# A change to a kernel

A Trainium2 kernel in raw Bass. Each change is traced through the code before it is run; then its result is given, and at the end why.

## The inputs

From the reference program:

~~~python
kernel_name = 'mk_prb_d1_jaxref_r8_18aa20'
~~~

The reference program's inputs, by name, type and shape:

~~~text
L0_attn_x: float32 [2, 1024, 256]
L0_attn_wq_down: float32 [256, 192]
L0_attn_wq_nope: float32 [192, 2048]
L0_attn_wq_rope: float32 [192, 1024]
L0_attn_wkv_down: float32 [256, 64]
L0_attn_wv_up: float32 [64, 3072]
L0_attn_wk_nope: float32 [64, 2048]
L0_attn_wk_rope: float32 [64, 1024]
L0_attn_wo: float32 [3072, 256]
L0_ffn_gate_w: float32 [32, 256]
L0_ffn_w_gate_proj: float32 [32, 96, 256]
L0_ffn_w_up_proj: float32 [32, 96, 256]
L0_ffn_w_down_proj: float32 [32, 256, 96]
~~~

## The kernel

This version passes the check below. Parts that the changes do not touch are left out, as marked.

~~~python
import numpy as np
import concourse.bass as bass
import concourse.mybir as mybir
from contextlib import ExitStack
F32 = mybir.dt.float32
F32R = mybir.dt.float32r
BF16 = mybir.dt.bfloat16
ALU = mybir.AluOpType
ACT = mybir.ActivationFunctionType
AXX = mybir.AxisListType.X
B, T, C = 2, 1024, 256
N = B * T
H, DN, DR = 16, 128, 64
D = DN + DR
QR, KVR = 192, 64
E, I, TOPK = 32, 96, 8
P = 128
NT = N // P
CH = 512
NCH = N // CH
TPC = CH // P
PAIRS = H // 2
SCALE = 1.0 / D ** 0.5
EPS = 1e-5
MASKED = -float(2 ** 120)
IT = E * I // P
PAIRSWAP = [x ^ 1 for x in range(32)]
def ge(engine, semaphore, value):
    if not isinstance(value, int) or value > 0:
        engine.wait_ge(semaphore, value)
def tensors(nc, ctx, specs):
    return [ctx.enter_context(nc.sbuf_tensor(name, shape, dt)) for name, shape, dt in specs]
def fold_nope(nc, raw_a, out):
    qn = raw_a[:, 0:512].rearrange("p (e n) -> p e n", e=2)
    kn = raw_a[:, 512:640].rearrange("p (e n) -> p e n", e=2)
    for part in range(2):
        for at, e in ((0, 1), (64, 0)):
            mm = nc.tensor.matmul(out[:, part * P + at:part * P + at + 64], qn[:, e, part * P:(part + 1) * P],
                                  kn[:, e, :], start=True, stop=True)
    return mm
def prepare(nc, d, keep):
    ctx = ExitStack()
    with ctx:
        ident = keep["ident"]
        x, xn, wl, wkg, stats, mv, var, std, rinv, tmp = tensors(nc, ctx, [
            ("x", [P, NT, C], F32), ("xn", [P, NT, C], F32),
            ("wl", [P, 2, 3 * P], F32), ("wkg", [P, 2, KVR + E], F32),
            ("stats", [P, NT, 6], F32), ("mv", [P, NT, 2], F32), ("var", [P, NT], F32), ("std", [P, NT], F32),
            ("rinv", [P, NT], F32), ("rtmp", [P, NT], F32)])
        xT, = tensors(nc, ctx, [("xT", [P, 2, N], F32)])
        ps_t = [[ctx.enter_context(nc.psum_tensor(f"ps_t{h}{k}", [P, CH], F32)) for k in range(2)] for h in range(2)]
        ps_l = [ctx.enter_context(nc.psum_tensor(f"ps_l{k}", [P, CH], F32)) for k in range(3)]
# ... lines 53 to 58 stand in the diff
        latent_ready, natural_ready = sem("latent_ready"), sem("natural_ready")
        hi_copied, lo_done, ahead_loaded, xT_stored = sem("hi_copied"), sem("lo_done"), sem("ahead_loaded"), sem("xT_stored")
        block = ctx.enter_context(nc.Block())
        xv = d["x"].rearrange("(n p) c -> p n c", p=P)
        @block.sync
        def _(sp):
            for g in range(NCH):
                sp.dma_start(x[:, g * TPC:(g + 1) * TPC, :], xv[:, g * TPC:(g + 1) * TPC, :]).then_inc(x_loaded[g], 16)
# ... lines 67 to 73 stand in the diff
            sp.dma_start(keep["raw_b"][:, :], d["b"][0]).then_inc(ahead_loaded, 16)
            for g in range(NCH):
                sp.wait_ge(xT_ready, 2 * (g + 1))
# ... lines 77 to 80 left out
        def _(dve):
            def normalise(g):
                tiles = range(g * TPC, (g + 1) * TPC)
                q = slice(g * TPC, (g + 1) * TPC)
# ... lines 85 to 87 left out
                dve.wait_ge(stats_done, TPC * (g + 1))
                for t in tiles:
                    nc.vector.bn_aggr(mv[:, t, :], stats[:, t, :]).then_inc(aggregated, 1)
                dve.wait_ge(aggregated, TPC * (g + 1))
                nc.vector.tensor_scalar(var[:, q], mv[:, q, 1], EPS, None, ALU.add).then_inc(norm_step, 1)
# ... lines 93 to 99 left out
                nc.vector.tensor_scalar(tmp[:, q], tmp[:, q], -0.5, 1.5, ALU.mult, ALU.add).then_inc(norm_step, 1)
# ... lines 101 to 103 left out
                for t in tiles:
                    nc.vector.tensor_scalar(xn[:, t, :], x[:, t, :], mv[:, t, 0:1], rinv[:, t:t + 1],
                                            ALU.subtract, ALU.mult).then_inc(normed, 1)
            def low_parts(g):
# ... lines 108 to 110 left out
                for count, lo, ps, hi in (
# ... lines 112 to 117 left out
                    nc.vector.tensor_tensor(lo, ps, hi.bitcast(F32), ALU.subtract).then_inc(lo_done, 1)
# ... lines 119 to 138 left out
        def _(act):
            act.dma_start(ident[:, :], d["ident"]).then_inc(ident_loaded, 16)
            def root(g):
                act.wait_ge(norm_step, 6 * g + 1)
                nc.scalar.activation(std[:, g * TPC:(g + 1) * TPC], var[:, g * TPC:(g + 1) * TPC], ACT.Sqrt).then_inc(std_done, 1)
            def take_xT(g):
                act.wait_ge(transposed, 2 * TPC * (g + 1))
                for k in range(2):
                    nc.scalar.activation(xT[:, k, g * CH:(g + 1) * CH], ps_t[g % 2][k][:, :], ACT.Copy).then_inc(xT_ready, 1)
# ... lines 148 to 151 left out
            for g in range(NCH):
# ... lines 153 to 173 left out
                nat = ps_n[:, 0:TPC * (KVR + E)].rearrange("p (t n) -> p t n", t=TPC)
                nc.scalar.activation(keep["kvn"][:, g * TPC:(g + 1) * TPC, :], nat[:, :, 0:KVR], ACT.Copy).then_inc(hi_copied, 1)
                nc.scalar.activation(keep["logits"][:, g * TPC:(g + 1) * TPC, :], nat[:, :, KVR:KVR + E], ACT.Copy).then_inc(hi_copied, 1)
        @block.tensor
        def _(pe):
            pe.wait_ge(ident_loaded, 16)
            def turn(g):
                ge(pe, xT_ready, 2 * (g - 1))
                for j in range(TPC):
                    t = g * TPC + j
                    pe.wait_ge(normed, t + 1)
# ... lines 185 to 191 stand in the diff
                    turn(g + 1)
                pe.wait_ge(xT_ready, 2 * (g + 1))
                for m, lows in ((2, 3), (0, 4), (1, 5)):
                    ge(pe, lo_done, 5 * (g - 1) + lows if g else 0)
                    ge(pe, hi_copied, 7 * (g - 1) + lows if g else 0)
# ... lines 197 to 202 stand in the diff
                        mm = nc.tensor.matmul(ps_n[:, j * (KVR + E):(j + 1) * (KVR + E)], xT[:, k, (g * TPC + j) * P:(g * TPC + j + 1) * P],
                                              wkg[:, k, :], start=k == 0, stop=k == 1)
                mm.then_inc(natural_ready, 1)
                if g == 1:
# ... lines 207 to 209 left out
                    fold_nope(nc, keep["raw_a"], ps_t[0][0]).then_inc(folded, 1)
ROUND = 1024
UNITS = ROUND // CH
SLOTS = 3
UP_AT, DOWN_AT, TW = C, 2 * C, 3 * C
TURN_EXPERTS = SLOTS * P // I
assert TURN_EXPERTS * I == SLOTS * P and IT % SLOTS == 0
def load_routing(sp, d, to, slot, turn, loaded):
    for expert in range(slot * P // I, (slot * P + P - 1) // I + 1):
        first, end = max(0, expert * I - slot * P), min(P, (expert + 1) * I - slot * P)
        source = d["wT"][bass.ds(turn * TURN_EXPERTS + expert, 1), :].broadcast_to([end - first, ROUND])
# ... lines 221 to 227 stand in the diff
    for b in range(B):
        for name in STAGE:
            if (name in ("B", "WA") and b) or (first and b == 0 and name in ("Lp", "Yp0", "Yp1")):
                continue
            if last and (name == "WA" or (b and name in PROLOGUE)):
# ... lines 233 to 235 left out
FIRST, LATER, LAST = misc_order(first=True), misc_order(), misc_order(last=True)
AFTER_FIRST = len(PROLOGUE) + len(FIRST)
# ... lines 238 to 253 left out
def misc_predecessor(i, b, name):
    if b is None:
        at = PROLOGUE.index(name) - 2
        return (0, None, PROLOGUE[at]) if at >= 0 else None
    if isinstance(i, int) and i == 0:
        at = FIRST.index((b, name)) - 2
        return (0, *FIRST[at]) if at >= 0 else (0, None, PROLOGUE[at])
    at = (LAST if isinstance(i, int) and i == PAIRS - 1 else LATER).index((b, name)) - 2
# ... lines 262 to 276 left out
def pieces():
    got = [(e, t, 0, (t + 1) * P) for e in range(2) for t in range(TPC)]
    for t in range(TPC, 2 * TPC):
        for e in range(2):
            got += [(e, t, 0, CH), (e, t, CH, (t + 1) * P - CH)]
    return got
PIECES = pieces()
NP = len(PIECES)
# ... lines 285 to 290 stand in the diff
U = 2 * STEPS
TURNS = {1: (0, 1), 4: (2, 3)}
def is_first(i):
    return isinstance(i, int) and i == 0
def is_last(i, b=None):
    return isinstance(i, int) and i == PAIRS - 1 and b in (None, B - 1)
def attend(nc, d, keep):
    ctx = ExitStack()
    with ctx:
        khi, klo, kvn = keep["khi"], keep["klo"], keep["kvn"]
        qhi, qlo = ([[ctx.enter_context(nc.sbuf_tensor(f"q{w}{b}{e}", [P, T], F32R)) for e in range(2)] for b in range(B)]
# ... lines 302 to 304 left out
        rest, shifted, top, total = tensors(nc, ctx, [
            ("rest", [P, NT, E], F32), ("shifted", [P, NT, E], F32), ("top", [P, NT, 8], F32), ("total", [P, NT], F32)])
        logits, w2 = keep["logits"], keep["w2"]
# ... lines 308 to 316 left out
        bank = lambda name: ctx.enter_context(nc.psum_tensor(name, [P, CH], F32))
# ... lines 318 to 321 left out
        sem = lambda name: ctx.enter_context(nc.semaphore(name))
        a_loaded, b_loaded = sem("a_loaded"), sem("b_loaded")
        route_step, route_exp = sem("route_step"), sem("route_exp")
        scores_ready, exp_done, pv_done = sem("scores_ready"), sem("exp_done"), sem("pv_done")
        misc_ready = sem("misc_ready")
        piece_ready, piece_max, halves_joined = sem("piece_ready"), sem("piece_max"), sem("halves_joined")
        shift0_done, shift1_done = sem("shift0_done"), sem("shift1_done")
        a_split, b_split = keep["a_split"], sem("b_split")
        w_transposed, w_rows, w_stored = sem("w_transposed"), sem("w_rows"), sem("w_stored")
        rope_in, rope_sin, rope_sum = sem("rope_in"), sem("rope_sin"), sem("rope_sum")
        hi_done, latent_lo, rope_lo = sem("hi_done"), sem("latent_lo"), sem("rope_lo")
        sum_pool, sum_dve = sem("sum_pool"), sem("sum_dve")
        o_copied, rec_done, on_done, ohi_done, olo_done, y_added = (sem("o_copied"), sem("rec_done"), sem("on_done"),
# ... lines 335 to 388 left out
        def _(pe):
# ... lines 390 to 398 left out
            def fold_b(i, b):
# ... lines 400 to 402 left out
                def products(out):
                    for e in range(2):
                        for h in range(2):
                            mm = nc.tensor.matmul(out[64 * e:64 * e + 64, 0:C], vt[:, e, h, :], wo[:, e, h, :], start=h == 0, stop=h == 1)
                    return mm
                side(i, b, "B", products)
            def project(i, b, name, p, to_b):
# ... lines 410 to 418 left out
                def products(out):
                    for n, (w, x) in enumerate(passes):
                        mm = nc.tensor.matmul(out[:, :], w, x, start=n == 0, stop=n == len(passes) - 1)
                    return mm
                side(i, b, name, products)
            def piece(s, n, b):
                e, t, k0, keys = PIECES[n]
                ge(pe, piece_max, s * NP + n - 1)
                if n == 0:
                    pe.wait_ge(hi_done, s * 12 + 8)
                if n == 8:
                    pe.wait_ge(hi_done, s * 12 + 12)
                out = ps_m[n % 2]
                diagonal = k0 + keys == (t + 1) * P
                mm = nc.tensor.matmul(out[:, 0:keys], qhi[b][e][:, t * P:(t + 1) * P], khi[b][e][:, k0:k0 + keys],
                                      start=True, stop=not diagonal)
                if diagonal:
                    mm = nc.tensor.matmul(out[:, keys - P:keys], mask16[:, :], ident16[:, :], start=False, stop=True)
                mm.then_inc(piece_ready, 1)
# ... lines 438 to 444 stand in the diff
                if k == 0:
                    pe.wait_ge(shift0_done, s * 8 + 8)
                if k == TPC:
                    pe.wait_ge(shift1_done, s * 8 + 8)
                ge(pe, exp_done, u - 2)
# ... lines 450 to 467 left out
            def turn_weights(chunks):
                pe.wait_ge(route_step, 2 * NT + 6)
                pe.wait_ge(piece_max, B * PAIRS * NP)
                for g in chunks:
                    ge(pe, w_rows, g - 1)
                    for j in range(TPC):
                        mm = nc.tensor.transpose(ps_m[g % 2][0:E, j * P:(j + 1) * P], w2[:, g * TPC + j, :], ident[:, :])
                    mm.then_inc(w_transposed, 1)
            def row_sums(i, b, name, s, c):
                for e in range(2):
                    pe.wait_ge(*sums(s, c, 7 if c else 3, e))
                def products(out):
                    for e in range(2):
                        mm = nc.tensor.matmul(out[64 * e:64 * e + 64, :], ones[:, 0:64], first[:, c, e, :], start=True, stop=True)
# ... lines 482 to 492 left out
            def body(i):
                for b in range(B):
                    s = i * 2 + b
                    earlier = b == 1 or not is_first(i)
                    p = i + 1 if b else i
                    for k in range(STEPS):
                        def side_work(half):
                            for name in SIDE.get((k, half), ()):
# ... lines 501 to 505 left out
                                elif name == "Lp":
                                    if earlier:
                                        row_sums(i, b, name, s - 1, 1)
                                elif name == "L0":
                                    row_sums(i, b, name, s, 0)
                                elif name[:2] == "Yp":
                                    if earlier:
                                        project_out(i, b, name, s - 1, 1, int(name[2]))
                                elif name[0] == "Y":
                                    project_out(i, b, name, s, 0, int(name[1]))
# ... lines 516 to 521 stand in the diff
                        maxima(0)
                        side_work(0)
                        scores(s, b, k, 1)
                        maxima(1)
                        if k:
                            values(s, b, k - 1)
                        elif earlier:
                            values(s - 1, 1 - b, STEPS - 1)
                        maxima(2)
                        side_work(1)
                        maxima(3)
                        if is_last(i, b) and k in TURNS:
# ... lines 534 to 540 stand in the diff
            values(s, 1, STEPS - 1)
            n = BEFORE_LAST + len(LAST)
            for e in range(2):
                pe.wait_ge(*sums(s, 1, 7, e))
            pe.wait_ge(y_added, s * 4 + 2)
            for e in range(2):
                mm = nc.tensor.matmul(ps_x[n % 2][64 * e:64 * e + 64, :], ones[:, 0:64], first[:, 1, e, :], start=True, stop=True)
            mm.then_inc(misc_ready, 1)
# ... lines 549 to 555 left out
        def _(act):
# ... lines 557 to 571 left out
            def first_free(i, b, c):
                if c == 0:
                    if b == 1:
                        act.wait_ge(misc_ready, misc(i, 0, "L0")[0] + 1)
                    elif not is_first(i):
                        act.wait_ge(misc_ready, misc(i, 0, "QR0")[0] - 2)
                elif b == 1 or not is_first(i):
                    act.wait_ge(misc_ready, misc(i, b, "Lp")[0] + 1)
            def latent_hi(i, b, c, to_b):
# ... lines 581 to 583 left out
                nc.scalar.activation(qhi[to_b][1][0:64, cs], ps_x[x][0:64, :], ACT.Copy).then_inc(hi_done, 1)
                nc.scalar.activation(qhi[to_b][0][64:P, cs], ps_x[x][64:P, :], ACT.Copy).then_inc(hi_done, 1)
            def rope_hi(s, c, to_b):
                cs = slice(c * CH, (c + 1) * CH)
                for g, to in ((2 * c, qhi), (2 * c + 1, khi)):
                    act.wait_ge(rope_sum, s * 4 + g + 1)
                    nc.scalar.activation(to[to_b][0][0:64, cs], t1[0:64, g, :], ACT.Copy).then_inc(hi_done, 1)
                    nc.scalar.activation(to[to_b][1][64:P, cs], t1[64:P, g, :], ACT.Copy).then_inc(hi_done, 1)
            def shift_matrix(s, c):
                if c == 0:
                    act.wait_ge(piece_max, s * NP + 8)
# ... lines 595 to 612 left out
            def body(i):
                for b in range(B):
                    s = i * 2 + b
                    earlier = b == 1 or not is_first(i)
                    for k in range(STEPS):
                        if k in (0, TPC):
                            first_free(i, b, k // TPC)
                        exponent(s, k, 0)
                        if k == 3 and not is_last(i, b):
                            latent_hi(i, b, 0, 1 - b)
# ... lines 623 to 629 stand in the diff
                                latent_hi(i, b, 1, 1 - b)
                                rope_hi(s + 1, 0, 1 - b)
                            if earlier:
                                last = misc(i, 0, "Y1")[0] if b else misc(i, 0, "QR0")[0] - 1
# ... lines 634 to 636 left out
                        if k == 5 and not is_last(i, b):
                            rope_hi(s + 1, 1, 1 - b)
                        if k == 7:
                            out_hi(s, 0, misc(i, b, "Yp1")[0] if earlier else None)
                        if k == 8 and not is_last(i, b):
                            shift_matrix(s + 1, 0)
                        if is_last(i, b) and k - 1 in TURNS:
                            for g in TURNS[k - 1]:
                                act.wait_ge(rope_lo, 8 * B * PAIRS)
                                act.wait_ge(w_transposed, g + 1)
                                nc.scalar.activation(wst[:, g * CH:(g + 1) * CH], ps_m[g % 2][0:E, :], ACT.Copy).then_inc(w_rows, 1)
                        if is_last(i, b) and k in (6, 7):
                            act.wait_ge(keep["xT_loaded"], 16)
                            nc.scalar.activation(keep["xhi"][k - 6][:, 0:ROUND], keep["xtf"][:, k - 6, :], ACT.Copy).then_inc(keep["x_hi"], 1)
# ... lines 651 to 663 stand in the diff
            copy_out(s, 1)
            out_hi(s, 1, BEFORE_LAST + len(LAST) - 1)
        @block.vector
        def _(dve):
            def rope_products(i, b, name, g, s):
                n, x = misc(i, b, name)
                c = g // 2
                ge(dve, rope_lo, (s - 1) * 8 + 2 * g + 2)
# ... lines 672 to 674 left out
            def latent_low(i, b, c, s, to_b):
                _, x = misc(i, b, f"QL{c}")
                cs = slice(c * CH, (c + 1) * CH)
                dve.wait_ge(hi_done, s * 12 + 2 * c + 2)
                nc.vector.tensor_tensor(qlo[to_b][1][0:64, cs], ps_x[x][0:64, :], qhi[to_b][1][0:64, cs].bitcast(F32),
                                        ALU.subtract).then_inc(latent_lo, 1)
                nc.vector.tensor_tensor(qlo[to_b][0][64:P, cs], ps_x[x][64:P, :], qhi[to_b][0][64:P, cs].bitcast(F32),
                                        ALU.subtract).then_inc(latent_lo, 1)
            def split_a(i, b, p):
# ... lines 684 to 689 left out
                nc.vector.tensor_tensor(rlo[:, :], raw_a[:, 640:1024], rhi[:, :].bitcast(F32), ALU.subtract).then_inc(a_split, 1)
                nc.vector.tensor_tensor(llo[:, :], ps_x[x][:, 0:256], lhi[:, :].bitcast(F32), ALU.subtract).then_inc(a_split, 1)
            def split_b(i, b):
# ... lines 693 to 696 left out
                nc.vector.tensor_tensor(blo[:, :], ps_x[x][:, 0:256], bhi[:, :].bitcast(F32), ALU.subtract).then_inc(b_split, 1)
            def join_halves(s):
                dve.wait_ge(piece_max, s * NP + NP)
                ge(dve, shift1_done, s * 8)
                nc.vector.tensor_tensor(nm1c[:, :], nm1[:, 0, :], nm1[:, 1, :], ALU.min).then_inc(halves_joined, 1)
            def maximum(s, n):
                e, t, k0, keys = PIECES[n]
                dve.wait_ge(piece_ready, s * NP + n + 1)
                if n == 0:
                    ge(dve, shift0_done, s * 8)
                if n == 8:
                    ge(dve, halves_joined, s)
                col = e * TPC + t % TPC
                to = nm0[:, col:col + 1] if t < TPC else nm1[:, int(k0 > 0), col:col + 1]
                nc.vector.tensor_reduce(out=to, in_=ps_m[n % 2][:, 0:keys], axis=AXX, op=ALU.max, negate=True).then_inc(piece_max, 1)
            def add_probs(s, k):
# ... lines 713 to 718 left out
                nc.vector.tensor_tensor(first[:, c, 0, off:], first[:, c, 0, off:], probs(k, 0), ALU.add).then_inc(sum_dve, 1)
            def normalise(n, x, s, c):
# ... lines 721 to 725 left out
                ge(dve, olo_done, s * 2 + c)
                nc.vector.tensor_tensor(on[:, :], oe[:, :], rec[:, :], ALU.mult).then_inc(on_done, 1)
            def add_out(n, x, s, b, c, m):
                dve.wait_ge(misc_ready, n + 1)
                ge(dve, y_added, s * 4 + 2 * c + m - 4)
                at = slice(b * T + c * CH, b * T + (c + 1) * CH)
                nc.vector.tensor_tensor(yacc[:, m, at], yacc[:, m, at], ps_x[x][:, :], ALU.add).then_inc(y_added, 1)
            def rope(i, b, c, s):
                for g, name in ((2 * c, f"QR{c}"), (2 * c + 1, f"KR{c}")):
                    rope_products(i, b, name, g, s)
            def body(i):
                for b in range(B):
# ... lines 738 to 744 stand in the diff
                        if k == 2 and earlier:
                            normalise(*misc(i, b, "Lp"), s - 1, 1)
                        if k in (3, 4) and not is_last(i, b):
# ... lines 748 to 756 stand in the diff
                                if k in (5, 6) and earlier:
                                    add_out(*misc(i, b, f"Yp{k - 5}"), s - 1, 1 - b, 1, k - 5)
                                if k == 7 and b == 0 and not is_last(i):
# ... lines 760 to 777 stand in the diff
                dve.wait_ge(route_step, 2 * NT + 2)
                dve.wait_ge(route_exp, 1)
                nc.vector.tensor_tensor(rest[:, :, :], rest[:, :, :], shifted[:, :, :], ALU.mult).then_inc(route_step, 1)
                dve.wait_ge(route_step, 2 * NT + 3)
                nc.vector.tensor_reduce(out=total[:, :], in_=rest[:, :, :], axis=AXX, op=ALU.add).then_inc(route_step, 1)
                dve.wait_ge(route_step, 2 * NT + 4)
                nc.vector.reciprocal(total[:, :], total[:, :]).then_inc(route_step, 1)
                dve.wait_ge(route_step, 2 * NT + 5)
                nc.vector.tensor_tensor(w2[:, :, :], rest[:, :, :], total[:, :].rearrange("p (n o) -> p n o", o=1).broadcast_to([P, NT, E]),
# ... lines 787 to 795 stand in the diff
            n = BEFORE_LAST + len(LAST)
            normalise(n, n % 2, s, 1)
            for m in range(2):
                add_out(n + 1 + m, (n + 1 + m) % 2, s, 1, 1, m)
        @block.gpsimd
        def _(pool):
            def rope_sum_of(s, g):
                c = g // 2
                pool.wait_ge(rope_in, s * 8 + 2 * g + 2)
                nc.gpsimd.tensor_tensor(sh[:, g, :], sh[:, g, :], sinv[:, c * CH:(c + 1) * CH], ALU.mult).then_inc(rope_sin, 1)
                pool.wait_ge(rope_sin, s * 4 + g + 1)
                nc.gpsimd.tensor_tensor(t1[:, g, :], t1[:, g, :], sh[:, g, :], ALU.add).then_inc(rope_sum, 1)
            def rope_low(s, g, to_b, before):
                c = g // 2
                cs = slice(c * CH, (c + 1) * CH)
                hi, lo = (khi, klo) if g % 2 else (qhi, qlo)
                pool.wait_ge(*before)
                pool.wait_ge(rope_sum, s * 4 + g + 1)
                pool.wait_ge(hi_done, s * 12 + 4 + 2 * (g + 1))
                for e, rows in ((0, slice(0, 64)), (1, slice(64, P))):
                    ge(pool, rope_lo, s * 8 + 2 * g + e)
                    nc.gpsimd.tensor_tensor(lo[to_b][e][rows, cs], t1[rows, g, :], hi[to_b][e][rows, cs].bitcast(F32),
                                            ALU.subtract).then_inc(rope_lo, 1)
                pool.wait_ge(rope_lo, s * 8 + 2 * g + 2)
            def add_probs(s, k):
# ... lines 821 to 826 left out
                nc.gpsimd.tensor_tensor(first[:, c, 1, off:], first[:, c, 1, off:], probs(k, 1), ALU.add).then_inc(sum_pool, 1)
            def out_low(s, c):
                pool.wait_ge(ohi_done, s * 2 + c + 1)
                nc.gpsimd.tensor_tensor(olo[:, :], on[:, :], ohi[:, :].bitcast(F32), ALU.subtract).then_inc(olo_done, 1)
            def body(i):
                for b in range(B):
                    s = i * 2 + b
                    earlier = b == 1 or not is_first(i)
# ... lines 835 to 843 left out
                    for k in range(TPC + 1, STEPS):
# ... lines 845 to 848 left out
                        else:
                            before = sums(s, 1, k - TPC, 1)
                        if is_last(i, b) and k in (8, 9):
                            pool.wait_ge(keep["x_hi"], k - 7)
                            nc.gpsimd.tensor_tensor(keep["xlo"][k - 8][:, 0:ROUND], keep["xtf"][:, k - 8, :],
                                                    keep["xhi"][k - 8][:, 0:ROUND].bitcast(F32), ALU.subtract).then_inc(keep["x_lo"], 1)
                        if is_last(i, b) and k == 10:
                            pool.wait_ge(keep["expert_hi"], 1)
                            nc.gpsimd.tensor_tensor(keep["wlo"][0], keep["raw"][0], keep["whi"][0].bitcast(F32),
# ... lines 858 to 867 stand in the diff
    ctx = ExitStack()
    with ctx:
        yacc, w2, ident = keep["yacc"], keep["w2"], keep["ident"]
        xtf, xhi, xlo = (keep[name] for name in ("xtf", "xhi", "xlo"))
        raw, whi, wlo, routing = (list(keep[name]) for name in ("raw", "whi", "wlo", "routing"))
        for held, name, width, dt in ((raw, "raw", TW, F32), (whi, "whi", TW, F32R), (wlo, "wlo", TW, F32R),
                                      (routing, "routing", ROUND, F32)):
            for q in range(len(held), SLOTS):
                held.append(ctx.enter_context(nc.sbuf_tensor(f"{name}{q}", [P, width], dt))[:, :])
        xres, yout = tensors(nc, ctx, [
            ("xres", [P, NT, C], F32), ("yout", [P, NT, C], F32)])
        gs, hf, hh, hl = tensors(nc, ctx, [
# ... lines 880 to 886 stand in the diff
        x_hi, x_lo, expert_hi, expert_lo = (keep[n] for n in ("x_hi", "x_lo", "expert_hi", "expert_lo"))
        gate_ready, up_ready, silu_done, gated, h_done, h_hi, h_lo, down_done = (
            sem("gate_ready"), sem("up_ready"), sem("silu_done"), sem("gated"), sem("h_done"),
            sem("h_hi"), sem("h_lo"), sem("down_done"))
        y_summed, y_transposed, y_final, stored = sem("y_summed"), sem("y_transposed"), sem("y_final"), sem("stored")
        block = ctx.enter_context(nc.Block())
        UR = IT * UNITS
        ROUNDS = N // ROUND
        TR = ROUND // P
# ... lines 896 to 902 left out
        def _(sp):
# ... lines 904 to 907 left out
            for r in range(ROUNDS):
                def body(i):
                    for q in range(SLOTS):
                        sp.wait_ge(expert_lo, i * SLOTS + (r * IT + q + 1))
                        sp.dma_start(raw[q], d["e"][i * SLOTS + (q + SLOTS)]).then_inc(w_loaded[q], 16)
                        if not isinstance(i, int) or r or q:
                            before = (q - 1) % SLOTS
                            sp.wait_ge(gated, i * (SLOTS * UNITS) + (r * UR + q * UNITS))
                            load_routing(sp, d, routing[before], before, i + (r * (IT // SLOTS) + (q > 0)), routing_loaded[before])
                    if isinstance(i, int) and r + 1 < ROUNDS:
                        sp.wait_ge(x_lo, 2 * (r + 1))
                        sp.dma_start(xtf[:, :, :], d["xT"][:, :, (r + 1) * ROUND:(r + 2) * ROUND]).then_inc(x_loaded, 16)
                        sp.dma_start(xres[:, :, :], xv).then_inc(res_loaded, 16)
                    if isinstance(i, int) and r:
                        sp.wait_ge(y_final, r * TR)
                        sp.dma_start(ov[:, (r - 1) * TR:r * TR, :], yout[:, (r - 1) * TR:r * TR, :]).then_inc(stored, 16)
                tiles_loop(sp, body)
            at = (ROUNDS - 1) * TR
            for half in range(2):
                tiles = slice(at + half * (TR // 2), at + (half + 1) * (TR // 2))
                sp.wait_ge(y_final, tiles.stop)
                sp.dma_start(ov[:, tiles, :], yout[:, tiles, :]).then_inc(stored, 16)
            sp.wait_ge(stored, 16 * (ROUNDS + 1))
            for q in range(SLOTS):
                sp.wait_ge(w_loaded[q], 16 * (1 + ROUNDS * (IT // SLOTS)))
                sp.wait_ge(routing_loaded[q], ROUTED * ((q < SLOTS - 1) + ROUNDS * (IT // SLOTS)))
        @block.tensor
        def _(pe):
# ... lines 936 to 955 stand in the diff
                pe.wait_ge(x_lo, 2 * r + 2)
                def body(i):
                    for q in range(SLOTS):
                        for c in range(UNITS):
                            n = i * (SLOTS * UNITS) + (r * UR + q * UNITS + c)
                            tokens = slice((r * UNITS + c) * CH, (r * UNITS + c + 1) * CH)
                            if c == 0:
                                pe.wait_ge(expert_lo, i * SLOTS + (r * IT + q + 1))
                            ge(pe, silu_done, n)
                            for out_ps, w0, done in ((ps_g, 0, gate_ready), (ps_u, UP_AT, up_ready)):
                                if done is up_ready:
                                    ge(pe, h_done, n)
                                for k in range(2):
# ... lines 969 to 971 left out
                                    mm = nc.tensor.matmul(out_ps[:, :], wlo[q][:, cols], xhi[k][:, tokens], start=False, stop=k == 1)
                                mm.then_inc(done, 1)
                            if c:
                                down(r, i, q, c - 1, isinstance(i, int) and q == 0)
                            elif q:
# ... lines 977 to 987 stand in the diff
                act.wait_ge(x_loaded, 16 * (r + 1))
                for k in range(2):
                    nc.scalar.activation(xhi[k][:, r * ROUND:(r + 1) * ROUND], xtf[:, k, :], ACT.Copy).then_inc(x_hi, 1)
            def split_weights(turn, q, n):
                act.wait_ge(w_loaded[q], turn * 16 + 16)
                ge(act, down_done, n * UNITS - UNITS * (SLOTS - 1))
                nc.scalar.activation(whi[q], raw[q], ACT.Copy).then_inc(expert_hi, 1)
            for r in range(ROUNDS):
                def body(i):
                    for q in range(SLOTS):
                        for c in range(UNITS):
# ... lines 999 to 1001 left out
                            nc.scalar.activation(gs[:, c, :], ps_g[:, :], ACT.Silu).then_inc(silu_done, 1)
# ... lines 1003 to 1006 left out
                    if isinstance(i, int) and r + 1 < ROUNDS:
# ... lines 1008 to 1010 left out
        def _(dve):
            def split_x(r):
                for k in range(2):
                    dve.wait_ge(x_hi, 2 * r + k + 1)
                    at = slice(r * ROUND, (r + 1) * ROUND)
                    nc.vector.tensor_tensor(xlo[k][:, at], xtf[:, k, :], xhi[k][:, at].bitcast(F32), ALU.subtract).then_inc(x_lo, 1)
# ... lines 1017 to 1029 stand in the diff
                        for c in range(UNITS):
                            n = i * (SLOTS * UNITS) + (r * UR + q * UNITS + c)
                            dve.wait_ge(silu_done, n + 1)
                            dve.wait_ge(routing_loaded[q], i * ROUTED + (r * (IT // SLOTS) + 1) * ROUTED)
# ... lines 1034 to 1036 left out
                            ge(dve, h_lo, n - 1)
                            nc.vector.tensor_tensor(hf[:, c, :], gs[:, c, :], ps_u[:, :], ALU.mult).then_inc(h_done, 1)
                            if c == 0:
                                split_weights((q + 1) % SLOTS, i * SLOTS + (r * IT + q + 1))
# ... lines 1041 to 1054 stand in the diff
                def body(i):
                    for q in range(SLOTS):
                        for c in range(UNITS):
                            n = i * (SLOTS * UNITS) + (r * UR + q * UNITS + c)
                            pool.wait_ge(h_hi, n + 1)
                            ge(pool, down_done, n - 1)
                            nc.gpsimd.tensor_tensor(hl[:, c, :], hf[:, c, :], hh[:, c, :].bitcast(F32), ALU.subtract).then_inc(h_lo, 1)
                tiles_loop(pool, body)
def build(nc, d, out):
    ctx = ExitStack()
    with ctx:
# ... lines 1066 to 1078 left out
        keep["routing_loaded"] = [ctx.enter_context(nc.semaphore(f"routing_loaded{q}")) for q in range(SLOTS)]
        keep["w_loaded"] = [ctx.enter_context(nc.semaphore(f"w_loaded{q}")) for q in range(SLOTS)]
# ... lines 1081 to 1093 left out
def laid_out(inputs):
# ... lines 1095 to 1097 left out
    wkg = np.concatenate([wkvd, g["L0_ffn_gate_w"].T], axis=1)
# ... lines 1099 to 1135 left out
def kernel(**inputs):
# ... lines 1137 to 1141 left out
    d["xT"] = nc.dram_tensor("xT_scratch", [P, 2, N], F32, kind="Internal").ap()
# ... lines 1143 to 1147 left out
~~~

## The check

Each version is built for the chip and then run in the instruction-level simulator with its race detector on. The run must end, and the outputs must be finite and agree with the reference within bounds. A version can fail by a data race, a semaphore race, a deadlock, NaN or inf, wrong values, a read of memory that it has not written, or a refusal by the build. The simulator fills memory that was never written with NaN and refuses most reads of bytes that still belong to an earlier tile.

## Change 1, to the kernel above

~~~diff
--- before.py
+++ after.py
@@ -53,6 +53,7 @@
         ps_n = ctx.enter_context(nc.psum_tensor("ps_n", [P, CH], F32))
         sem = lambda name: ctx.enter_context(nc.semaphore(name))
         x_loaded = [sem(f"x_loaded{g}") for g in range(NCH)]
+        wkg_loaded = sem("wkg_loaded")
         y_zeroed, ident_loaded, consts16_done, folded = sem("y_zeroed"), sem("ident_loaded"), sem("consts16_done"), sem("folded")
         weights_loaded, stats_done, aggregated, norm_step = sem("weights_loaded"), sem("stats_done"), sem("aggregated"), sem("norm_step")
         std_done, normed, transposed, xT_ready = sem("std_done"), sem("normed"), sem("transposed"), sem("xT_ready")
@@ -67,7 +68,7 @@
                 if g == 0:
                     sp.dma_start(wl[:, :, :], d["wl"]).then_inc(weights_loaded, 16)
                 if g == 1:
-                    sp.dma_start(wkg[:, :, :], d["wkg"]).then_inc(weights_loaded, 16)
+                    sp.dma_start(wkg[:, :, :], d["wkg"]).then_inc(wkg_loaded, 16)
             for name, to in (("cos", keep["cosv"]), ("sin", keep["sinv"]), ("ones", keep["ones"]), ("mask", keep["raw_mask"])):
                 sp.dma_start(to[:, :], d[name]).then_inc(ahead_loaded, 16)
             sp.dma_start(keep["raw_a"][:, :], d["a"][0]).then_inc(ahead_loaded, 16)
@@ -185,7 +186,7 @@
                     for k in range(2):
                         nc.tensor.transpose(ps_t[g % 2][k][:, j * P:(j + 1) * P], xn[:, t, k * P:(k + 1) * P], ident[:, :]).then_inc(transposed, 1)
             turn(0)
-            pe.wait_ge(weights_loaded, 32)
+            pe.wait_ge(weights_loaded, 16)
             for g in range(NCH):
                 s = slice(g * CH, (g + 1) * CH)
                 if g + 1 < NCH - 1:
@@ -197,6 +198,7 @@
                     for k in range(2):
                         mm = nc.tensor.matmul(ps_l[m][:, :], wl[:, k, m * P:(m + 1) * P], xT[:, k, s], start=k == 0, stop=k == 1)
                     mm.then_inc(latent_ready, 1)
+                pe.wait_ge(wkg_loaded, 16)
                 ge(pe, hi_copied, 7 * g)
                 for j in range(TPC):
                     for k in range(2):
@@ -221,7 +223,7 @@
         sp.dma_start(to[first:end, :], source).then_inc(loaded, 16)
 ROUTED = 16 * 2
 STEPS = 12
-PROLOGUE = ["QR0", "KR0", "QR1", "KR1", "QL0", "QL1"]
+PROLOGUE = ["QR0", "KR0", "QL0", "QR1", "KR1", "QL1"]
 STAGE = ["QR0", "KR0", "QR1", "KR1", "Lp", "QL0", "QL1", "L0", "Yp0", "Yp1", "B", "WA", "Y0", "Y1"]
 def misc_order(first=False, last=False):
     got = []
@@ -285,6 +287,10 @@
 PIECE_AT = dict(zip([(5, 2), (5, 3)] + [(k, n) for k in (6, 7, 8, 9) for n in range(4)] + [(k, n) for k in (10, 11) for n in range(3)],
                     range(NP)))
 assert len(PIECE_AT) == NP
+OWN_AT = [(1, n) for n in range(4)] + [(k, n) for k in (2, 3) for n in (0, 0, 1, 2, 2, 3)]
+def own_pieces(k, slot):
+    return [2 * TPC + n for n, at in enumerate(OWN_AT) if at == (k, slot)]
+assert len(OWN_AT) == NP - 2 * TPC
 SIDE = {(0, 0): ["QR0"], (0, 1): ["KR0"], (1, 0): ["QR1"], (1, 1): ["KR1"], (2, 0): ["Lp"], (2, 1): ["QL0"], (3, 1): ["QL1"],
         (4, 1): ["L0"], (5, 1): ["Yp0"], (6, 1): ["Yp1"], (7, 0): ["B"], (7, 1): ["WA"], (10, 0): ["Y0"], (10, 1): ["Y1"]}
 assert [x for at in sorted(SIDE) for x in SIDE[at]] == STAGE
@@ -438,7 +444,12 @@
             def scores(s, b, k, e):
                 c, j, off, diagonal = step_of(k)
                 u = s * U + 2 * k + e
-                if k == 0 and e == 0:
+                started = not isinstance(s, int) or s > 0
+                if k == 0 and e == 0 and not started:
+                    pe.wait_ge(hi_done, 8)
+                    pe.wait_ge(latent_lo, 2)
+                    pe.wait_ge(rope_lo, 4)
+                if k == (0 if started else TPC) and e == 0:
                     pe.wait_ge(hi_done, s * 12 + 12)
                     pe.wait_ge(latent_lo, s * 4 + 4)
                     pe.wait_ge(rope_lo, s * 8 + 8)
@@ -516,6 +527,9 @@
                                 else:
                                     project(i, b, name, p, 1 - b)
                         def maxima(slot):
+                            if is_first(i) and b == 0:
+                                for n in own_pieces(k, slot):
+                                    piece(0, n, 0)
                             if (k, slot) in PIECE_AT and not is_last(i, b):
                                 piece(s + 1, PIECE_AT[k, slot], 1 - b)
                         scores(s, b, k, 0)
@@ -534,7 +548,7 @@
                             turn_weights(TURNS[k])
             for name in PROLOGUE:
                 project(0, None, name, 0, 0)
-            for n in range(NP):
+            for n in range(2 * TPC):
                 piece(0, n, 0)
             pairs_loop(pe, body)
             s = 2 * PAIRS - 1
@@ -623,7 +637,9 @@
                         exponent(s, k, 1)
                         if k == 0 and earlier:
                             copy_out(s - 1, 1)
-                        if k == 1:
+                        if k == 0 and b == 0 and is_first(i):
+                            rope_hi(0, 1, 0)
+                        if k == (1 if earlier else 3):
                             shift_matrix(s, 1)
                         if k == 3:
                             if not is_last(i, b):
@@ -651,13 +667,12 @@
                         if is_last(i, b) and k == 8:
                             act.wait_ge(keep["w_loaded"][0], 16)
                             nc.scalar.activation(keep["whi"][0], keep["raw"][0], ACT.Copy).then_inc(keep["expert_hi"], 1)
-                        if k == 6 and b == 0 and not earlier:
+                        if k == 9 and b == 0 and not earlier:
                             act.wait_ge(route_step, NT + 1)
                             nc.scalar.activation(shifted[:, :, :], shifted[:, :, :], ACT.Exp).then_inc(route_exp, 1)
             for c in range(2):
                 latent_hi(0, None, c, 0)
-            for c in range(2):
-                rope_hi(0, c, 0)
+            rope_hi(0, 0, 0)
             shift_matrix(0, 0)
             pairs_loop(act, body)
             s = 2 * PAIRS - 1
@@ -738,7 +753,7 @@
                     s = i * 2 + b
                     earlier = b == 1 or not is_first(i)
                     for k in range(STEPS):
-                        if k == 0:
+                        if k == 0 and earlier:
                             join_halves(s)
                         if k < 2 and not is_last(i, b):
                             rope(i, b, k, s + 1)
@@ -748,9 +763,12 @@
                             latent_low(i, b, k - 3, s + 1, 1 - b)
                         if k == 7 and b == 0:
                             split_b(i, b)
-                        if k == 4 and is_first(i):
-                            route_weights() if b else route_choice()
+                        if k == 4 and b and is_first(i):
+                            route_weights()
                         for slot in range(4):
+                            if not earlier:
+                                for n in own_pieces(k, slot):
+                                    maximum(0, n)
                             if (k, slot) in PIECE_AT and not is_last(i, b):
                                 maximum(s + 1, PIECE_AT[k, slot])
                             if slot == 2:
@@ -760,18 +778,25 @@
                                     split_a(i, b, i + 1)
                             if k == 10 and slot in (0, 2):
                                 add_out(*misc(i, b, f"Y{slot // 2}"), s, b, 0, slot // 2)
+                        if k == 3 and not earlier:
+                            join_halves(s)
                         if k % TPC or k > TPC:
                             add_probs(s, k)
                         if k == 4:
                             normalise(*misc(i, b, "L0"), s, 0)
-            def route_choice():
-                for t in range(NT):
-                    nc.vector.max(top[:, t, :], logits[:, t, :]).then_inc(route_step, 1)
-                dve.wait_ge(route_step, NT)
-                nc.vector.tensor_tensor(shifted[:, :, :], logits[:, :, :], top[:, :, 0:1].broadcast_to([P, NT, E]),
-                                        ALU.subtract).then_inc(route_step, 1)
-                for t in range(NT):
-                    nc.vector.match_replace(rest[:, t, :], top[:, t, :], logits[:, t, :], MASKED * 64).then_inc(route_step, 1)
+                        if k in (6, 7, 8) and b == 0 and is_first(i):
+                            route_choice(k - 6)
+            def route_choice(part):
+                if part == 0:
+                    for t in range(NT):
+                        nc.vector.max(top[:, t, :], logits[:, t, :]).then_inc(route_step, 1)
+                elif part == 1:
+                    dve.wait_ge(route_step, NT)
+                    nc.vector.tensor_tensor(shifted[:, :, :], logits[:, :, :], top[:, :, 0:1].broadcast_to([P, NT, E]),
+                                            ALU.subtract).then_inc(route_step, 1)
+                else:
+                    for t in range(NT):
+                        nc.vector.match_replace(rest[:, t, :], top[:, t, :], logits[:, t, :], MASKED * 64).then_inc(route_step, 1)
             def route_weights():
                 dve.wait_ge(route_step, 2 * NT + 1)
                 nc.vector.tensor_tensor(rest[:, :, :], rest[:, :, :], logits[:, :, :], ALU.not_equal).then_inc(route_step, 1)
@@ -787,9 +812,8 @@
                                         ALU.mult).then_inc(route_step, 1)
             for c in range(2):
                 rope(0, None, c, 0)
-            for c in range(2):
                 latent_low(0, None, c, 0, 0)
-            for n in range(NP):
+            for n in range(2 * TPC):
                 maximum(0, n)
             pairs_loop(dve, body)
             s = 2 * PAIRS - 1
@@ -858,10 +882,11 @@
                                                     ALU.subtract).then_inc(keep["expert_lo"], 1)
                         if k in (5, 6, 8, 9) and not is_last(i, b):
                             rope_low(s + 1, k - 5 if k < 7 else k - 6, 1 - b, before)
-            for g in range(4):
-                rope_sum_of(0, g)
-            for g in range(4):
-                rope_low(0, g, 0, (rope_sum, 4))
+            for c in range(2):
+                for g in (2 * c, 2 * c + 1):
+                    rope_sum_of(0, g)
+                for g in (2 * c, 2 * c + 1):
+                    rope_low(0, g, 0, (rope_sum, 2 * c + 2))
             pairs_loop(pool, body)
             out_low(2 * PAIRS - 1, 1)
 def mix(nc, d, keep, out):
@@ -880,7 +905,7 @@
             ("gs", [P, 2, CH], F32), ("hf", [P, 2, CH], F32), ("hh", [P, 2, CH], F32R), ("hl", [P, 2, CH], F32R)])
         bank = lambda name: ctx.enter_context(nc.psum_tensor(name, [P, CH], F32))
         ps_y = [[bank(f"ps_y{m}{c}") for c in range(UNITS)] for m in range(2)]
-        ps_g, ps_u, ps_t = bank("ps_g"), bank("ps_u"), bank("ps_tr")
+        ps_g, ps_u, ps_t = bank("ps_g"), bank("ps_u"), [bank(f"ps_tr{k}") for k in range(2)]
         sem = lambda name: ctx.enter_context(nc.semaphore(name))
         x_loaded, res_loaded, w_loaded = keep["xT_loaded"], sem("res_loaded"), keep["w_loaded"]
         routing_loaded = keep["routing_loaded"]
@@ -936,20 +961,19 @@
             def down(r, i, q, c, first):
                 pe.wait_ge(h_lo, i * (SLOTS * UNITS) + (r * UR + q * UNITS + c + 1))
                 if first:
-                    ge(pe, y_summed, r * 4)
+                    ge(pe, y_summed, (r - 1) * 4 + 2 * c + 2 if r else 0)
                 for m in range(2):
                     cols = slice(DOWN_AT + m * P, DOWN_AT + (m + 1) * P)
                     nc.tensor.matmul(ps_y[m][c][:, :], whi[q][:, cols], hh[:, c, :], start=first, stop=False, skip_group_check=True)
                     nc.tensor.matmul(ps_y[m][c][:, :], whi[q][:, cols], hl[:, c, :], start=False, stop=False, skip_group_check=True)
                     mm = nc.tensor.matmul(ps_y[m][c][:, :], wlo[q][:, cols], hh[:, c, :], start=False, stop=True, skip_group_check=True)
                 mm.then_inc(down_done, 1)
-            def turn_back(r):
-                for t in range(TR):
-                    if t % 2 == 0:
-                        pe.wait_ge(y_summed, r * 4 + 2 * (t // TPC) + 2)
-                        ge(pe, y_final, r * TR + t)
+            def turn_back(r, c):
+                pe.wait_ge(y_summed, r * 4 + 2 * c + 2)
+                for t in range(c * TPC, (c + 1) * TPC):
+                    ge(pe, y_final, r * TR + t - t % 2 - 2)
                     for m in range(2):
-                        mm = nc.tensor.transpose(ps_t[:, (t % 2) * C + m * P:(t % 2) * C + (m + 1) * P],
+                        mm = nc.tensor.transpose(ps_t[t // 2 % 2][:, (t % 2) * C + m * P:(t % 2) * C + (m + 1) * P],
                                                  yacc[:, m, r * ROUND + t * P:r * ROUND + (t + 1) * P], ident[:, :])
                     mm.then_inc(y_transposed, 1)
             for r in range(ROUNDS):
@@ -977,11 +1001,15 @@
                                 down(r, i, q - 1, UNITS - 1, isinstance(i, int) and q == 1)
                             elif not isinstance(i, int):
                                 down(r, i - 1, SLOTS - 1, UNITS - 1, False)
+                            elif r:
+                                down(r - 1, IT // SLOTS - 1, SLOTS - 1, UNITS - 1, False)
                     if isinstance(i, int) and r:
-                        turn_back(r - 1)
+                        for c in range(UNITS):
+                            turn_back(r - 1, c)
                 tiles_loop(pe, body)
-                down(r, IT // SLOTS - 1, SLOTS - 1, UNITS - 1, False)
-            turn_back(ROUNDS - 1)
+            turn_back(ROUNDS - 1, 0)
+            down(ROUNDS - 1, IT // SLOTS - 1, SLOTS - 1, UNITS - 1, False)
+            turn_back(ROUNDS - 1, 1)
         @block.scalar
         def _(act):
             def split_x(r):
@@ -1017,13 +1045,13 @@
             def split_weights(q, n):
                 dve.wait_ge(expert_hi, n + 1)
                 nc.vector.tensor_tensor(wlo[q], raw[q], whi[q].bitcast(F32), ALU.subtract).then_inc(expert_lo, 1)
-            def add_residual(r):
+            def add_residual(r, c):
                 dve.wait_ge(res_loaded, 16)
-                for t in range(0, TR, 2):
+                for t in range(c * TPC, (c + 1) * TPC, 2):
                     dve.wait_ge(y_transposed, r * TR + t + 2)
                     for h in range(2):
                         n = r * TR + t + h
-                        nc.vector.tensor_tensor(yout[:, n, :], xres[:, n, :], ps_t[:, h * C:(h + 1) * C], ALU.add).then_inc(y_final, 1)
+                        nc.vector.tensor_tensor(yout[:, n, :], xres[:, n, :], ps_t[t // 2 % 2][:, h * C:(h + 1) * C], ALU.add).then_inc(y_final, 1)
             for r in range(ROUNDS):
                 def body(i):
                     for q in range(SLOTS):
@@ -1041,14 +1069,16 @@
                     if isinstance(i, int) and r + 1 < ROUNDS:
                         split_x(r + 1)
                     if isinstance(i, int) and r:
-                        add_residual(r - 1)
+                        for c in range(UNITS):
+                            add_residual(r - 1, c)
                 tiles_loop(dve, body)
                 for c in range(UNITS):
                     dve.wait_ge(down_done, (r + 1) * UR - (UNITS - 1 - c))
                     for m in range(2):
                         at = slice(r * ROUND + c * CH, r * ROUND + (c + 1) * CH)
                         nc.vector.tensor_tensor(yacc[:, m, at], yacc[:, m, at], ps_y[m][c][:, :], ALU.add).then_inc(y_summed, 1)
-            add_residual(ROUNDS - 1)
+                    if r == ROUNDS - 1:
+                        add_residual(r, c)
         @block.gpsimd
         def _(pool):
             for r in range(ROUNDS):
~~~

### Trace

1. Hunks in order.
- `prepare`: new semaphore `wkg_loaded`. The `wkg` DMA increments it, PE waits `weights_loaded` 16 instead of 32, and `wkg_loaded` 16 comes before the natural matmuls.
- `PROLOGUE` is reordered, which changes misc numbers and `ps_x` banks for QL0, QR1 and KR1.
- `OWN_AT` and `own_pieces` spread pieces 8..23 of sequence 0 over k=1..3.
- PE `scores`: split waits for s=0. PE `maxima`: own pieces. The PE prologue now runs 8 pieces.
- ACT: `rope_hi(0,1,0)` moves to k=0, `shift_matrix(0,1)` to k=3, and the routing exp to k=9.
- DVE: `join_halves(0)` moves to the end of k=3. Own maxima go in the slots, route choice is cut in three, and the prologue is interleaved.
- Pool: prologue is interleaved by c.
- `mix`: `ps_t` becomes two banks. The last down of a round is deferred, and `turn_back` and `add_residual` are split by c.

2. `wkg` load. Does each matmul see its weights? `wl` alone raises `weights_loaded` to 16, and its readers follow `pe.wait_ge(weights_loaded, 16)`. `wkg` alone raises `wkg_loaded` to 16, and PE waits for it before the first read. The Trainium skill's DMA page says only the full 16 of a DMA means that its data landed, and each wait is now for one DMA. Closed.

3. PROLOGUE order: QR0=0, KR0=1, QL0=2, QR1=3, KR1=4, QL1=5. Bank is n%2, and the predecessor is n-2. QL0 needs QR0 consumed, QR1 needs KR0, KR1 needs QL0, and QL1 needs QR1. DVE consumes QR0, KR0, QL0, QR1, KR1, QL1 in that order. `latent_low` c=0 waits `hi_done` 2, which ACT gives from `latent_hi(0, None, 0, 0)`, the first in its prologue. For c=1 it is 4, from the next call. The predecessor lookup is by name; its consumer counts are in lines left out. No cycle shows here.

4. Pool prologue. g=0 and g=1: `rope_sum` 2, `hi_done` 6 and 8. ACT gives 4 from the latents and 8 after `rope_hi(0,0,0)`, which waits `rope_sum` 1 and 2. Those are met. g=2 and g=3 want `hi_done` 10 and 12, which now come from ACT at k=0 of the body.

5. Scores at s=0, k=0. `hi_done` 8, `latent_lo` 2 and `rope_lo` 4 cover the c=0 columns. `shift0_done` 8 comes from `shift_matrix(0, 0)`, which needs `piece_max` 8, and prologue pieces 0..7 give it. ACT then runs exponent (0,0), exponent (0,1) and `rope_hi(0,1,0)`. The latter needs `rope_sum` 4, fed by the DVE prologue's `rope_in`. So `hi_done` reaches 12 without help from PE beyond k=0.

6. PE at k=0, i=0, b=0: scores e0, no own piece, QR0 (n=6), scores e1, KR0 (n=7). DVE at k=0 runs `rope(0,0,0,1)`, which consumes n=6 and n=7. It needs `rope_lo` 2 and 4, both met. `misc_ready` is 8 afterwards.

7. PE at k=1. `own_pieces(1, 0)` = [8], slot 1 = [9], slot 2 = [10], slot 3 = [11]. The order printed is: scores e0; `maxima(0)`; `side_work(0)`; scores e1; `maxima(1)`; `values(s, b, 0)`; `maxima(2)`; `side_work(1)`; `maxima(3)`. SIDE gives (1,0) → QR1 and (1,1) → KR1.
- Piece 8: `ge(pe, piece_max, s * NP + n - 1)` = 7, and `piece_max` stands at 8. `hi_done` 12 is met by step 5.
- QR1, n=8: predecessor QR0, consumed. `misc_ready` becomes 9.
- Piece 9: needs `piece_max` 8. Met.
- Piece 10: needs `piece_max` 9, so `maximum(0, 8)` must be done. KR1 comes only after this wait in the PE stream.

8. Does DVE reach `maximum(0, 8)` before it needs KR1? DVE at k=1 begins with `if k < 2 and not is_last(i, b): rope(i, b, k, s + 1)`. That line stands ahead of `for slot in range(4):`, where the new own maxima are. `rope(0, 0, 1, 1)` runs `for g, name in ((2 * c, f"QR{c}"), (2 * c + 1, f"KR{c}"))`, so it takes QR1 and then KR1. `rope_products` starts with `n, x = misc(i, b, name)`. Its body lines 672 to 674 are left out, but they consume the projection in `ps_x[x]`, and n serves only a `misc_ready` wait of n+1, as in `add_out`. For KR1 n=9, so that is `misc_ready` 10. The count is 9 until PE issues KR1.

9. The cycle: PE at piece 10 waits for `piece_max` 9. Only `maximum` increments that, next in DVE's queue behind the KR1 rope products. DVE waits for `misc_ready` 10, which PE increments behind piece 10. The Trainium skill's tensor page calls DVE strict FIFO, and PE's reordering pulls only LDWEIGHTS ahead of matmuls. Neither stream can pass its wait. Could the rope gate of `rope_lo` 6 and 8 change this? Pool supplies those after `hi_done` 10 and 12, so DVE really arrives at the KR1 wait. Nothing else increments either semaphore.

10. Was this absent before? Pieces of the next sequence start at `(5, 2)`, after both ropes, and all 24 pieces of sequence 0 stood in the prologue on both engines. Only the new slots at k=1 meet the ropes.

11. The remaining places, briefly. Piece counts: 4+12 = 16 = 24-8. `mix` banks: 4+1+1+2 = 8, which fits PSUM. The deferred down at r=1 waits `h_lo` 7*6+4+2 = 48, already met by round 0, and DVE's `down_done` 48 follows it. First writes in r=1 wait `y_summed` 2 and 4, after the reads of the matching `ps_y`. `ps_t` bank 0 at t=4 waits `y_final` 2, and bank 1 at t=6 waits 4. The final sequence takes 6, then transposes, then down, then 8, with no cycle. Routing: ACT's exp at k=9 wants `route_step` 17, given by DVE at k=7.

12. Weighing. The `mix` and `prepare` parts hold together. The first body of `attend` should stall at k=1 on every schedule, with PE before piece 10 and DVE before KR1. No race or wrong value is met earlier. One unseen element is the exact wait in `rope_products`; without it the PSUM read would race, which the passing code cannot have. The forecast is a hang.

Verdict before the run: it deadlocks (chance of passing: 4 in 100).

### Result

The version deadlocked.

~~~text
DeadlockException: Deadlock detected!
simulate(): machine quiescent with 25 timeline(s) still parked — deadlock:
  core 0 I-2869: parked on SemWait { wait: SyncWait { sync_type: semaphore, id: 139, ant_name: Some("scores_ready"), wait_mode: sem_ge_imm, wait_value: Some(5), wait_reg: None }, receive_overhead_ns: 8 }
  core 0 I-3976: parked on SemWait { wait: SyncWait { sync_type: semaphore, id: 142, ant_name: Some("misc_ready"), wait_mode: sem_ge_imm, wait_value: Some(10), wait_reg: None }, receive_overhead_ns: 7 }
[cut]
~~~

## Trying a fix

Step 9 names it: the parked `misc_ready` 10 is DVE's KR1 wait, while PE holds piece 10 for `piece_max` 9. ACT's `scores_ready` 5 follows; the message is cut. A repair must issue KR1 before piece 10; changing `OWN_AT` moves both engines' slots together.

~~~diff
--- before.py
+++ after.py
@@ -288,5 +288,5 @@
                     range(NP)))
 assert len(PIECE_AT) == NP
-OWN_AT = [(1, n) for n in range(4)] + [(k, n) for k in (2, 3) for n in (0, 0, 1, 2, 2, 3)]
+OWN_AT = [(1, n) for n in (0, 1, 3, 3)] + [(k, n) for k in (2, 3) for n in (0, 0, 1, 2, 2, 3)]
 def own_pieces(k, slot):
     return [2 * TPC + n for n, at in enumerate(OWN_AT) if at == (k, slot)]
~~~

Pieces 8 and 9 need only `piece_max` 7 and 8, so PE reaches KR1, DVE finishes its ropes, and pieces 10 and 11 follow in slot 3. The count stays 16. At k=3 DVE waits for `hi_done` 14, which ACT gives after `exponent(s, 3, 0)`, ahead of piece 20's need for `piece_max` 19. The left-out waits and the `mix` changes, which the run had not reached, remain a moderate risk. Chance of passing: 84 in 100.

The patched version passed the check.

The patched version passes: with KR1 issued before piece 10, the first trip ends, and the checked run meets no second fault; it was not run on a chip. The patch cures the fault. It gives up only the even spread at k=1, with pieces 10 and 11 together in slot 3. Issuing KR1 before piece 10 is not the only repair, as the text of the try has it: taking `maximum(0, 8)` ahead of the KR1 rope products on DVE would also break this cycle (not run). Giving `misc_ready` 10 to DVE and `scores_ready` 5 to ACT rested on left-out lines. The `prepare` and `mix` hunks were not tested alone.

## Why change 1 failed

The rule comes from the code: two in-order engines must not each wait ahead of the instruction that releases the other. Before change 1 all 24 pieces of sequence 0 ran in the prologue on both engines, so none met the ropes of the loop. In the patched version DVE still takes KR1 ahead of `maximum(0, 8)`. A chip would hang on the failing version too: the skill pages make DVE a strict FIFO and let PE pull only LDWEIGHTS ahead (not run).

The trace in hindsight. Steps 7 to 9 decided it. Step 8 inferred the KR1 wait from left-out lines of `rope_products`; the message shows a parked wait of that value, though it does not name the engine. Step 1 is wrong on one bank: QL0 goes from number 4 to number 2 in `PROLOGUE`, so by n%2 it keeps its `ps_x` bank, and only QR1 and KR1 change theirs; the verdict does not rest on this. Step 3 left the consumer counts open, and the failing run got past the prologue. Step 11 named no second fault, and the patched version passes with those `mix` changes in it.

To carry over. When work moves from a prologue into the slots of a loop shared by two in-order engines, write both engines' order for that first trip and check that the two engines never each wait ahead of the instruction that releases the other, including work placed before the slot loop.
